# A change to a kernel

A Trainium2 kernel in raw Bass. Each change is traced through the code before it is run; then its result is given, and at the end why.

## The inputs

From the reference program:

~~~python
kernel_name = 'mk_gnn_resnorm_d4_gnn_r8_03eb74'
~~~

The reference program's inputs, by name, type and shape:

~~~text
x: float32 [1250, 1024]
src: int32 [21250]
dst: int32 [21250]
edge_type_8: int32 [21250]
L0_gnn_W: float32 [1024, 1024]
L0_gnn_b: float32 [1024]
L1_gnn_W_self0: float32 [1024, 1024]
L1_gnn_W_neigh0: float32 [1024, 1024]
L1_gnn_b0: float32 [1024]
L1_gnn_W_self1: float32 [1024, 1024]
L1_gnn_W_neigh1: float32 [1024, 1024]
L1_gnn_b1: float32 [1024]
L2_gnn_rms_w: float32 [1024]
L2_gnn_W_down: float32 [1024, 256]
L2_gnn_Wl: float32 [256, 256]
L2_gnn_Wr: float32 [256, 256]
L2_gnn_att: float32 [4, 64]
L2_gnn_W_up: float32 [256, 1024]
L3_gnn_weight: float32 [8, 1024, 1024]
L3_gnn_root: float32 [1024, 1024]
L3_gnn_bias: float32 [1024]
L3_gnn_w_gate: float32 [2048, 1024]
L3_gnn_b_gate: float32 [1024]
~~~

## The kernel

This version passes the check below. Parts that the changes do not touch are left out, as marked.

~~~python
from contextlib import ExitStack
import concourse.bass as bass
from concourse import mybir
F32 = mybir.dt.float32
F32R = mybir.dt.float32r
F16 = mybir.dt.float16
I32 = mybir.dt.int32
ALU = mybir.AluOpType
ACT = mybir.ActivationFunctionType
AX = mybir.AxisListType
N = 1250
D = 1024
NT = 10
EP = 128
ET = 167
E_LAST = 41
NREL = 8
ROWS = [128] * 9 + [98]
# ... lines 19 to 24 left out
RMS_EPS = 1e-6
# ... lines 26 to 29 left out
NX, NL, NZ, NB, NPT, NA, LAG = 4, 4, 7, 3, 11, 3, 5
# ... lines 31 to 56 left out
        self.h, self.step, self.n, self.at, self.total = h, step, 0, {}, 0
    def tick(self, *key):
        self.n += self.step
        self.at[key] = self.n
        return self.h, self.step
    def __call__(self, *key):
        return self.h, self.at[key] if Signal.counted else self.at.get(key, 0)
    def now(self):
        return self.h, self.n
class Banks:
# ... lines 67 to 79 left out
    def at(self, *key):
        return self.tiles[self.of.get(key, 0)]
    def taken_out(self, signal, *key):
        h, step = signal.tick("bank", *key)
        self.out[key] = signal.now()
        return h, step
# ... lines 86 to 88 left out
    def wait_ge(self, h, v):
        if v > self.seen.get(h, 0):
            self.seen[h] = v
            self.e.wait_ge(h, v)
class Rehearsal:
    def op(self, *a, **k):
        return self
    wait_ge = then_inc = dma_start = indirect_dma_start = matmul = transpose = activation = mul = memset = op
# ... lines 97 to 102 left out
def program(nc, x, xt, src, dst, ety, w0, b0, ws0, wn0, bb0, ws1, wn1, bb1, rmsw, wdown, wl, wr, att, wup, wupt,
            wrel, wslab, root, bias, wgate, bgate, out):
    ctx = ExitStack()
    with ctx:
        def at(name, shape, dt, kb):
            return nc.alloc_sbuf_tensor_at(name, shape, dt, offset=BASE + int(kb * KB))
        def dram(name, shape, dt=F32):
            return nc.dram_tensor(name, shape, dt, kind="Internal").ap()
        T0 = [dram(f"T0_{i}", (TPAD, N)) for i in range(3)]
        TR = dram("TR", (RPAD, N))
        EM = dram("EM", (TPAD, N * 4))
        X1 = dram("X1", (N, D))
# ... lines 115 to 121 stand in the diff
        XL = dram("XL", (N, 256))
        XR = dram("XR", (N, 256))
        UD = dram("UD", (NBR, N, D))
        VD = dram("VD", (NBR, 2, 128, D))
        XD = dram("XD", (2, 128, NT, D), F16)
        UP = dram("UP", (128, 2, 8, 256))
# ... lines 128 to 132 left out
        def landed(name):
            s = Signal(ctx.enter_context(nc.semaphore(name)), 16)
            signals.append(s)
            return s
        P, V, A, G = steps("tensor_done"), steps("vector_done"), steps("scalar_done"), steps("gpsimd_done")
# ... lines 138 to 141 left out
        slab_in, bd_out = [landed(f"slab_in{i}") for i in range(5)], landed("bd_out")
        x_in, x1_out = [landed(f"x_in{i}") for i in range(NX)], [landed(f"x1_out{i}") for i in range(NX)]
        w_in, t_out = [landed(f"w_in{i}") for i in range(2)], [landed(f"t_out{i}") for i in range(5)]
        t_in, h_in = [landed(f"t_in{i}") for i in range(5)], [landed(f"h_in{i}") for i in range(NL)]
        z_in, x2_out = [landed(f"z_in{i}") for i in range(NZ)], [landed(f"x2_out{i}") for i in range(NZ)]
        rf_in, vf_out = [landed(f"rf_in{i}") for i in range(6)], [landed(f"vf_out{i}") for i in range(3)]
        up_in, up_out = landed("up_in"), landed("up_out")
        wd_in, xl_out, ed_out = landed("wd_in"), landed("xl_out"), landed("ed_out")
        w2_in, wut_in = [landed(f"w2_in{i}") for i in range(3)], landed("wut_in")
        xw_out, ww_out = [landed(f"xw_out{i}") for i in range(3)], [landed(f"ww_out{i}") for i in range(2)]
        slab_w, u_out = [landed(f"slab_w{i}") for i in range(6)], [landed(f"u_out{i}") for i in range(NU)]
# ... lines 153 to 159 stand in the diff
        tr_in, w3_in = [landed(f"tr_in{i}") for i in range(NA)], [landed(f"w3_in{i}") for i in range(3)]
        xs_in, out_put = [landed(f"xs_in{i}") for i in range(3)], [landed(f"out_put{i}") for i in range(8)]
        psum = Banks([ctx.enter_context(nc.psum_tensor(f"ps{i}", [128, 512], F32)) for i in range(8)], P.h)
# ... lines 163 to 165 left out
        zero_w = at("zero_w", [128, N], F32, 200.46875)
        bc = at("bc", [128, D], F32, 3)
# ... lines 168 to 173 stand in the diff
        tt = [at(f"tt{i}", [128, 256], F32, 11.75 + i) for i in range(5)]
        trash_i = at("trash_i", [128, 2], I32, 17.5)
# ... lines 176 to 182 left out
        dis = at("dis", [128, 10], F32, 18.03125)
        dinv = at("dinv", [128, 10], F32, 18.09375)
        rms = at("rms", [128, 10], F32, 18.15625)
        t10 = at("t10", [128, 10], F32, 18.21875)
        mvb = at("mvb", [128, NT, 2], F32, 18.28125)
        rsd = at("rsd", [128, NT], F32, 18.375)
        vpe = at("vpe", [128, NT], F32, 18.4375)
# ... lines 190 to 192 left out
        O = 19.5
# ... lines 194 to 231 left out
        ed = at("ed", [128, NT, 4], F32, O + 187.5)
# ... lines 233 to 247 left out
        sc = at("sc", [128, NREL], F32, 17.40625)
        smx = at("smx", [128, NREL + 1], F32, 17.4375)
# ... lines 250 to 256 stand in the diff
        gT = at("gT", [128, 2, N], F32, O + 80)
# ... lines 258 to 264 stand in the diff
        ml16 = at("ml16", [128, 8, 640], F16, mid + 20)
        whl16 = [at(f"whl16{i}", [128, 2, 8, 128], F16, O + (105, 113, 172.25)[i]) for i in range(3)]
# ... lines 267 to 298 left out
        heads = [(i, h) for i in range(NT) for h in range(4)]
# ... lines 300 to 304 left out
        def four(ps, r):
            return ps[:, :].rearrange("p (m c) -> p m c", m=4)[:, :, 0:r]
        def tensor(pe):
# ... lines 308 to 317 left out
            def equal_keys(n, ts):
                ps = psum.take("eq", n, ts[0], n=5)
                w.wait_ge(*V("key"))
                w.wait_ge(*G("const"))
# ... lines 322 to 357 left out
            sum_of(ps[:, 0:256], [(onesf[:, 0:1].broadcast_to([128, 128]), upt[:, k, :]) for k in range(8)]).then_inc(*P.tick("wmean"))
# ... lines 359 to 487 left out
            for g in range(BH):
                tall = TALL[g]
                for m0 in (0, tall // 2):
                    for m in range(m0, m0 + tall // 2):
                        psum.take("u", g, m)
                    for k in range(8):
                        t = sl[(8 * g + k) % NS]
                        w.wait_ge(*V("slab", 8 * g + k))
                        for m in range(m0, m0 + tall // 2):
# ... lines 497 to 510 left out
                            elif m == tall - 1:
                                i.then_inc(*P.tick("slab", 8 * g + k))
                P.at["slab", 8 * g + 7] = P.at["u", g, tall - 1]
# ... lines 514 to 523 stand in the diff
                    turn(ps, [(ps[0:ROWS[k], 128 * m:128 * m + r], pb[s][0:r, 128 * k:128 * k + ROWS[k]], ident[0:r, 0:r])
                              for m, k in enumerate(groups_of(k0))]).then_inc(*P.tick("pt", i, h, k0))
                def weighted_sum(g):
                    i, h = heads[g]
                    r = ROWS[i]
                    if h == 0:
                        psum.take("att", i, b=6 + i % 2)
                        w.wait_ge(*psum.empty("att", i))
                    w.wait_ge(*A("pt", i, h))
                    w.wait_ge(*V("pt", i, h))
                    sum_of(psum.at("att", i)[0:r, 65 * h:65 * h + 65],
                           [(pt[(3 * g + k // 4) % NPT][0:ROWS[k], k % 4, 0:r], xlx[0:ROWS[k], k, h, :])
                            for k in range(NT)]).then_inc(*P.tick("att", i, h))
# ... lines 537 to 697 left out
        def rsqrt(dve, w, y, v, t, *key):
            w.wait_ge(*A("sqrt", *key))
            dve.reciprocal(y, y).then_inc(*V.tick())
            w.wait_ge(*V.now())
            dve.tensor_tensor(t, v, y, ALU.mult).then_inc(*V.tick())
            w.wait_ge(*V.now())
            dve.tensor_tensor(t, t, y, ALU.mult).then_inc(*V.tick())
            w.wait_ge(*V.now())
            dve.tensor_scalar(out=t, in0=t, scalar1=-0.5, scalar2=1.5, op0=ALU.mult, op1=ALU.add).then_inc(*V.tick())
            w.wait_ge(*V.now())
            dve.tensor_tensor(y, y, t, ALU.mult).then_inc(*V.tick("rsqrt", *key))
# ... lines 709 to 719 left out
        def vector(dve):
# ... lines 721 to 762 left out
                dve.tensor_tensor(adr[:, n, s], ef[:, n, s], key[:, n, s], ALU.add).then_inc(*V.tick("adr", n, ts[-1]))
# ... lines 764 to 879 left out
            for d in TURN_D:
                r = ROWS[d]
                for g, (k0, n) in ((0, (0, 4)), (1, (4, 4)), (2, (8, 1)), (2, (9, 1))):
                    o = am[0:ROWS[k0], k0:k0 + n, 128 * d:128 * d + r]
                    if g == 1:
                        w.wait_ge(*P("am", d, g))
                        dve.tensor_copy(o, four(psum.at("am", d, g), r)).then_inc(*psum.taken_out(V, "am", d, g))
                    if k0 <= d < k0 + n:
                        if g == 1:
                            w.wait_ge(*V.now())
                        else:
                            w.wait_ge(*A("am", d, k0))
# ... lines 892 to 894 left out
            w_turn = [0]
            def low_weights(layer, n, q):
                for m in range(2):
# ... lines 898 to 901 left out
                    dve.tensor_tensor(wb[n][:, 1, :, c], wp[a][:, :, :], wb[n][:, 0, :, c].bitcast(F32),
                                      ALU.subtract).then_inc(*V.tick("wp", w_turn[0] - 1))
# ... lines 904 to 912 left out
            def finish_inner(q, i):
# ... lines 914 to 921 left out
                dve.scalar_tensor_tensor(out=tt[a][0:r, :], in0=ps[0:r, 256:512], scalar=dinv[0:r, i:i + 1], in1=tt[a][0:r, :],
                                         op0=ALU.mult, op1=ALU.add).then_inc(*psum.taken_out(V, "so", 0, q, i))
# ... lines 924 to 929 left out
            def finish_outer(q, i):
# ... lines 931 to 940 left out
                dve.scalar_tensor_tensor(out=o, in0=ps[0:r, 256:512], scalar=dinv[0:r, i:i + 1], in1=o, op0=ALU.mult,
                                         op1=ALU.add).then_inc(*psum.taken_out(V, "so", 1, q, i))
# ... lines 943 to 952 left out
            w.wait_ge(*bd_out("bd"))
            for layer in range(2):
# ... lines 955 to 959 left out
                for q in range(4):
# ... lines 961 to 974 left out
                    for i in range(NT):
# ... lines 976 to 979 left out
                        if i == 3 and q < 3:
# ... lines 981 to 988 stand in the diff
                    dve.tensor_tensor(wd[:, :, :], wd[:, :, :], rw[:, :, None].broadcast_to([128, 8, 256]),
                                      ALU.mult).then_inc(*V.tick("wd"))
# ... lines 991 to 1003 stand in the diff
                w.wait_ge(*s("last"))
# ... lines 1005 to 1011 left out
            for i in range(NT):
                r, ps = ROWS[i], psum.at("xlr", i)
                w.wait_ge(*P("xlr", i))
                dve.tensor_scalar(out=xlx[0:r, i, :, 0:64], in0=ps[0:r, 0:256].rearrange("p (h d) -> p h d", h=4),
                                  scalar1=rms[0:r, i:i + 1], scalar2=None, op0=ALU.mult).then_inc(*V.tick())
# ... lines 1017 to 1023 left out
            for i0, i1 in ((0, 5), (5, 9), (9, 10)):
                r, m = ROWS[i0], i1 - i0
                zz_ = zg[0:r, i0:i1, :] if i1 < 10 else zg9[0:r, :, :]
                zf = zz_.rearrange("p m f -> p (m f)")
                w.wait_ge(*V.now())
                for i in range(i0, i1):
                    dve.tensor_tensor(zz_[:, i - i0, :].rearrange("p (h d) -> p h d", h=4), xlx[0:r, i, :, 0:64],
                                      xrn[0:r, i, :].rearrange("p (h d) -> p h d", h=4), ALU.add).then_inc(*V.tick())
                w.wait_ge(*V.now())
                dve.scalar_tensor_tensor(out=zf, in0=zf, scalar=0.2, in1=zf, op0=ALU.mult, op1=ALU.max).then_inc(*V.tick())
# ... lines 1034 to 1044 stand in the diff
                w.wait_ge(*s("last"))
            def beside(n):
                pv, a = psum.at("wat", n)[:, 0:256].rearrange("p (g c) -> p g c", g=2), n % 2
                w.wait_ge(*A("wb_t", n))
                dve.tensor_tensor(wb_t[a][:, 1, :, :], pv, wb_t[a][:, 0, :, :].bitcast(F32), ALU.subtract).then_inc(
                    *psum.taken_out(V, "wat", n))
# ... lines 1051 to 1061 left out
            for b, t0 in enumerate(range(0, ET, NB)):
# ... lines 1063 to 1065 left out
                zl_, zr_, to = gl[a][:, 0:m, :], gr[a][:, 0:m, :], ee[:, t0:t0 + m, :].rearrange("p m h -> p (m h)")
# ... lines 1067 to 1071 left out
                                         op1=ALU.max).then_inc(*V.tick())
                w.wait_ge(*V.now())
# ... lines 1074 to 1080 stand in the diff
                    if SPLIT2[n] == b and n >= 3:
                        low2(n)
# ... lines 1083 to 1087 left out
            dve.tensor_reduce(out=smx[:, 0:NBR], in_=wmx[:, :].rearrange("p (r q) -> p r q", r=NBR), axis=AX.X,
                              op=ALU.max).then_inc(*V.tick())
# ... lines 1090 to 1107 stand in the diff
                w.wait_ge(*P("att", i, 3))
                dve.tensor_scalar(out=rd[0:r, a, :], in0=pv[:, :, 64], scalar1=1e-16, scalar2=None, op0=ALU.add).then_inc(*V.tick())
# ... lines 1110 to 1112 left out
                t = psum.taken_out(V, "att", i)
                V.at["gn", i] = V.n
                dve.tensor_tensor(gn[0:r, i, :].rearrange("p (h d) -> p h d", h=4), pv[:, :, 0:64],
                                  rd[0:r, a, :, None].broadcast_to([r, 4, 64]), ALU.mult).then_inc(*t)
            w.wait_ge(*P("wat", 15))
# ... lines 1118 to 1126 stand in the diff
                if 3 * g + 2 >= NPT:
                    w.wait_ge(*P("att", *heads[(3 * g + 2 - NPT) // 3]))
                dve.tensor_copy(pt[n][0:128, 0:1, 0:r], four(ps, r)[0:128, 0:1]).then_inc(*V.tick())
# ... lines 1130 to 1139 stand in the diff
            V.at["s9",] = V.n
            w.wait_ge(*P("s9"))
            w.wait_ge(*A("s9"))
            w.wait_ge(*A("gT", 9))
            for s in em_in:
# ... lines 1145 to 1174 left out
            dve.tensor_reduce(out=smx[0:NREL, NREL:], in_=psum.at("smx")[0:NREL, 0:128], axis=AX.X, op=ALU.max).then_inc(
# ... lines 1176 to 1181 left out
            for h in range(2):
                for o in range(8):
                    n = 8 * h + o
                    if h == 1 and o == 0:
                        w.wait_ge(*P("sc"))
                        dve.tensor_copy(sc[:, :], psum.at("sc")[:, 0:NREL]).then_inc(*psum.taken_out(V, "sc"))
# ... lines 1188 to 1393 left out
        def scalar(act):
            w = Waits(act)
            def root_of(y, v, vector_step, *key):
                w.wait_ge(*vector_step)
                act.activation(y, v, ACT.Sqrt).then_inc(*A.tick("sqrt", *key))
# ... lines 1399 to 1451 left out
            for i in range(NT):
# ... lines 1453 to 1455 left out
                act.activation(zt[a][0:r, :], zt[a][0:r, :], ACT.Identity, scale=rsd[0:r, i:i + 1],
                               bias=nmr[0:r, i:i + 1]).then_inc(*A.tick("x1", i))
# ... lines 1458 to 1464 left out
            for d in TURN_D:
                r = ROWS[d]
                w.wait_ge(*P("am", d, 0))
                act.activation(am[:, 0:4, 128 * d:128 * d + r], four(psum.at("am", d, 0), r), ACT.Copy).then_inc(
# ... lines 1469 to 1474 left out
                act.activation(am[0:98, 9:10, 128 * d:128 * d + r], four(psum.at("am", d, 2), r)[0:98, 1:2],
                               ACT.Copy).then_inc(*t)
            A.at["am",] = A.n
            w_turn = [0]
            def high_weights(layer, n, q):
                for m in range(2):
                    a = w_turn[0] % 2
                    w.wait_ge(*w_in[a](w_turn[0]))
                    if m == 0:
                        if layer == 0 and q == 0:
                            w.wait_ge(*P("am", 5 if n == 0 else 7, 2))
                            w.wait_ge(*bd_out("bd"))
# ... lines 1487 to 1508 left out
            def normalise_x2(i):
                r, a = ROWS[i], i % NZ
                w.wait_ge(*V("rs2", i))
                act.activation(zl[a][0:r, :], zl[a][0:r, :], ACT.Identity, scale=rsd[0:r, i:i + 1],
                               bias=nmr[0:r, i:i + 1]).then_inc(*A.tick("x2", i))
# ... lines 1514 to 1561 left out
            for i in range(NT):
                turned_rows("x2T", i, True)
# ... lines 1564 to 1572 stand in the diff
                    act.activation(xd[:, o, c0:c0 + cn], psum.at("xd", c, o)[:, 0:cn], ACT.Copy).then_inc(
                        *psum.taken_out(A, "xd", c, o))
# ... lines 1575 to 1581 stand in the diff
                    w.wait_ge(*P("wat", n - 3))
                elif n == 2:
# ... lines 1584 to 1596 left out
            for i in range(NT):
                r, a0 = ROWS[i], 128 * i * (N + 1)
                w.wait_ge(*V("ed", i))
                act.dma_start(diag[a0:a0 + (r - 1) * (N + 1) + 1:N + 1, :], ed[0:r, i, :]).then_inc(*ed_out.tick("last"))
            for s in t_out:
                w.wait_ge(*s("last"))
            def high_slab(q):
                if q < 2:
                    w.wait_ge(*V("ed", 9))
                elif q < 4:
                    w.wait_ge(*xl_out("last"))
                    w.wait_ge(*V("ed", 9))
# ... lines 1609 to 1617 left out
            def put_u(g, m):
# ... lines 1619 to 1625 left out
                act.activation(ue[a][0:rm, :], psum.at("u", g, m)[0:rm, :], ACT.Copy).then_inc(*t)
# ... lines 1627 to 1631 left out
            for n in range(16):
# ... lines 1633 to 1637 left out
                act.activation(wa_t[:, :], psum.at("wa", n)[:, 0:256], ACT.Copy).then_inc(*psum.taken_out(A, "wa", n))
                A.at["wa_t", n] = A.n
                for c, (c0, cn) in enumerate(CH):
# ... lines 1641 to 1644 left out
                    act.activation(xw_t[c][:, 0:cn], psum.at("xw", n, c)[:, 0:cn], ACT.Copy).then_inc(*t)
# ... lines 1646 to 1675 left out
                s.at["last",] = s.n
            act.activation(t10[:, 0:1], onesf[:, 0:1], ACT.Exp).then_inc(*A.tick())
# ... lines 1678 to 1701 stand in the diff
                    w.wait_ge(*P("gT", i - 1))
                    t = psum.taken_out(A, "gT", i - 1)
                    act.activation(gT[:, :, 128 * i - 128:128 * i], psum.at("gT", i - 1)[:, 0:256].rearrange(
                        "p (k c) -> p k c", k=2), ACT.Copy).then_inc(*t)
            w.wait_ge(*P("gT", 9))
            t = psum.taken_out(A, "gT", 9)
            A.at["gT", 9] = A.n
            act.activation(gT[:, :, 1152:1250], psum.at("gT", 9)[:, 0:256].rearrange("p (k c) -> p k c", k=2)[:, :, 0:98],
                           ACT.Copy).then_inc(*t)
# ... lines 1711 to 1724 left out
            def normalise_x3(tiles):
                for q in tiles:
                    r = ROWS[q]
                    w.wait_ge(*V("rs3", q))
                    act.activation(z3[q][0:r, :], z3[q][0:r, :], ACT.Identity, scale=rsd[0:r, q:q + 1],
                                   bias=nmr[0:r, q:q + 1]).then_inc(*A.tick())
# ... lines 1731 to 1743 left out
            for g in range(3):
# ... lines 1745 to 1748 left out
                act.activation(rsb[:, 512 * g:512 * g + u], psum.at("rsb", g)[:, 0:u], ACT.Copy).then_inc(*t)
# ... lines 1750 to 1772 left out
            def load_g(h):
                u = HW[h]
                w.wait_ge(*G("graw", h))
# ... lines 1776 to 1802 left out
            def to_rows(i):
                r, to = ROWS[i], on[i % 2] if i < 5 else on_end[i - 5]
                for j in range(2):
# ... lines 1806 to 1813 left out
                    act.activation(to[0:r, 512 * j:512 * j + 512], psum.at("out", i, j)[0:r, :], ACT.Copy).then_inc(*t)
            def put_out(i0, i1):
                root_of(rsd[:, i0:i1], vpe[:, i0:i1], V("vpe", "rs4", i0), "rs4", i0)
                for i in range(i0, i1):
                    if i % 2:
                        r, to = ROWS[i], on[i % 2] if i < 5 else on_end[i - 5]
                        w.wait_ge(*V("rs4", i0))
                        w.wait_ge(*A.now())
                        act.activation(to[0:r, :], to[0:r, :], ACT.Identity, scale=rsd[0:r, i:i + 1],
                                       bias=nmr[0:r, i:i + 1]).then_inc(*A.tick("outn", i))
# ... lines 1824 to 1847 left out
        def gpsimd(pool):
            w = Waits(pool)
            pool.memset(ei[:, :, :], 0).then_inc(*G.tick("ei"))
            pool.memset(zero_w[:, :], 0.0).then_inc(*G.tick("zero_w"))
            pool.memset(neg[:, :], NEG).then_inc(*G.tick("neg"))
            pool.memset(ident[:, :], 0.0).then_inc(*G.tick("ident"))
            pool.memset(lmask[:, :], 1.0).then_inc(*G.tick("lmask"))
            w.wait_ge(*G("ident"))
            pool.affine_select(out=ident[:, :], in_=ident[:, :], compare_op=ALU.not_equal, fill=1.0, base=0,
                               pattern=[[-1, 128]], channel_multiplier=1).then_inc(*G.tick())
            w.wait_ge(*G("lmask"))
            pool.affine_select(out=lmask[:, :], in_=lmask[:, :], compare_op=ALU.is_gt, fill=0.0, base=0,
                               pattern=[[-1, 128]], channel_multiplier=1).then_inc(*G.tick())
            pool.iota(trash_i[:, 0:1], pattern=[[0, 1]], base=N * N, channel_multiplier=1).then_inc(*G.tick())
            pool.iota(trash_i[:, 1:2], pattern=[[0, 1]], base=NREL * N * N, channel_multiplier=1).then_inc(*G.tick())
            pool.memset(onesf[:, :], 1.0).then_inc(*G.tick("const"))
            w.wait_ge(*V("ef"))
            for n, v in ((1, N), (2, NREL)):
                pool.affine_select(out=ef[:, n, :], in_=ef[:, n, :], compare_op=ALU.is_gt, fill=float(v),
                                   base=ET * (EP - 1) + E_LAST, pattern=[[-1, ET]], channel_multiplier=-ET).then_inc(
# ... lines 1868 to 1873 left out
            for t, n in enumerate(ORDER):
                if n == 0:
                    w.wait_ge(*t0_fill0("t0"))
                else:
                    w.wait_ge(*paced[0]("t0", n))
                    w.wait_ge(*paced[1]("t0", n))
                w.wait_ge(*t0_add[n].now())
                w.wait_ge(*V("adr", 0, min(t // 17 * 17 + 16, ET - 1)))
                add_counts(T0[n], 0, t, TPAD * N - 1).then_inc(*t0_add[n].tick(t))
            for s in t0_add:
# ... lines 1884 to 1893 stand in the diff
                w.wait_ge(*em_put.now())
                pool.indirect_dma_start(
                    out=diag, out_offset=bass.IndirectOffsetOnAxis(ap=adr[:, 0, t:t + 1], axis=0),
                    in_=ee[:, t, :], in_offset=None, bounds_check=TPAD * N - 1, oob_is_err=True).then_inc(*em_put.tick("last"))
            w.wait_ge(*xl_out("last"))
            for t in range(ET):
                a, m = (t // NB) % NG, t % NB
                if t // NB >= NG:
                    w.wait_ge(*V("ee", t // NB - NG))
                for to, table, row in ((gl, XL, 0), (gr, XR, 1)):
                    pool.indirect_dma_start(
                        out=to[a][:, m, :], out_offset=None, in_=table,
                        in_offset=bass.IndirectOffsetOnAxis(ap=ei[:, row, t:t + 1], axis=0)).then_inc(
                        *rows_in[a].tick(t // NB))
                if t >= LAG:
# ... lines 1909 to 1920 stand in the diff
                    w.wait_ge(*V("s9"))
                    w.wait_ge(*A("s9"))
# ... lines 1923 to 1927 left out
            for n in range(16):
# ... lines 1929 to 1932 left out
                pool.tensor_tensor(av, av, rsb[:, 640 * h:640 * h + HW[h]], ALU.mult).then_inc(*G.tick("root", n))
            def load_g(h):
                w.wait_ge(*gd_in("gd", h))
                pool.tensor_tensor(graw[:, :, 0:HW[h]], graw[:, :, 0:HW[h]],
                                   rsb[:, None, 640 * h:640 * h + HW[h]].broadcast_to([128, 2, HW[h]]), ALU.mult).then_inc(
                    *G.tick("graw", h))
            def load_gate(h, o):
# ... lines 1940 to 1948 left out
                pool.tensor_tensor(xa[:, 0:u], xa[:, 0:u], rsb[:, 640 * h:640 * h + u], ALU.mult).then_inc(*G.tick("xs", h, o))
# ... lines 1950 to 1957 left out
        def sync(sp):
            w = Waits(sp)
            def fill(table, value, r0, r1):
                u = value.shape[1]
                n = (r1 - r0) // 128 * (table.shape[1] // u)
                return sp.dma_start(table[r0:r1, :].rearrange("(p a) (b f) -> p (a b) f", p=128, f=u),
                                    value[:, None, :].broadcast_to([128, n, u]), allow_slow_non_contiguous=False)
            def bias_rows(v):
                return sp.dma_start(bc[:, :], v.rearrange("(a n) -> a n", a=1).broadcast_to([128, D]))
            w.wait_ge(*G("ei"))
            for n, a in enumerate((src, dst, ety)):
                whole = ET * (EP - 1)
                sp.dma_start(ei[0:EP - 1, n, :], a[0:whole].rearrange("(p t) -> p t", t=ET)).then_inc(*edges.tick())
                sp.dma_start(ei[EP - 1:EP, n, 0:E_LAST], a[whole:whole + E_LAST].rearrange("(p t) -> p t", p=1)).then_inc(
# ... lines 1972 to 1977 stand in the diff
                if n < 20:
                    i, c = 1 + n // 10, n % 10
                    fill(T0[i], zero_w, 128 * c, 128 * c + 128).then_inc(*s.tick("t0", i))
# ... lines 1981 to 1984 left out
            for c in range(80):
# ... lines 1986 to 1988 left out
                fill(TR, zero_w, 128 * c, 128 * c + 128).then_inc(*f.tick("tr"))
# ... lines 1990 to 1998 left out
            for k in range(NT):
                sp.dma_start(BD[128 * k:128 * k + ROWS[k], :], bp[0:ROWS[k], k, :].bitcast(F32)).then_inc(*bd_out.tick("bd"))
# ... lines 2001 to 2004 left out
            for i in range(NT):
                if i > 0 and i + 3 < NT:
                    w.wait_ge(*P("xT", i - 1, 1))
# ... lines 2008 to 2019 stand in the diff
                    w_turn[0] += 1
# ... lines 2021 to 2072 left out
            for q in range(4):
                for i in range(NT):
                    if q > 0 and i in (1, 4, 7):
                        c = 3 * q - 3 + i // 3
                        w.wait_ge(*G("neg"))
# ... lines 2078 to 2100 left out
            sp.dma_start(rw[:, :], rmsw.rearrange("(k p) -> p k", p=128), allow_slow_non_contiguous=True).then_inc(*wd_in.tick())
# ... lines 2102 to 2139 left out
            for b in range(LAST_B + 1):
# ... lines 2141 to 2148 left out
                for q in range(6, 16 * NBR):
                    if SPLIT_SLAB[q - 6] == b:
# ... lines 2151 to 2181 stand in the diff
                (h, rel), u = HALVES[n], NT * n + k
                c, rk = HW[h], ROWS[k]
# ... lines 2184 to 2187 left out
            def load3(s):
                if s < NW:
                    if s >= 3:
                        w.wait_ge(*V("w3", s - 3))
# ... lines 2192 to 2200 stand in the diff
            w.wait_ge(*V("s9"))
            w.wait_ge(*A("s9"))
            sp.dma_start(GD, gT[:, :, :]).then_inc(*gd_out.tick("gd"))
            sp.dma_start(brel[:, :], bias.rearrange("(k p) -> p k", p=128), allow_slow_non_contiguous=True).then_inc(*bg_in.tick())
            sp.dma_start(bg[:, :], bgate.rearrange("(k p) -> p k", p=128), allow_slow_non_contiguous=True).then_inc(*bg_in.tick("bg"))
# ... lines 2206 to 2341 left out
~~~

## The check

Each version is built for the chip and then run in the instruction-level simulator with its race detector on. The run must end, and the outputs must be finite and agree with the reference within bounds. A version can fail by a data race, a semaphore race, a deadlock, NaN or inf, wrong values, a read of memory that it has not written, or a refusal by the build. The simulator fills memory that was never written with NaN and refuses most reads of bytes that still belong to an earlier tile.

## Change 1, to the kernel above

~~~diff
--- before.py
+++ after.py
@@ -115,7 +115,7 @@
         X2 = dram("X2", (N, D))
         HD = dram("HD", (N, D))
         ZD = dram("ZD", (N, D))
-        BD = dram("BD", (N, N))
+        BD = dram("BD", (N + 1, N))
         XW = dram("XW", (2, 8, 128, N))
         WW = dram("WW", (2, 8, 128, 2, 2, 128))
         GD = dram("GD", (128, 2, N))
@@ -153,7 +153,8 @@
         u_in, v_in, xd_out, xd_in = [landed(f"u_in{i}") for i in range(4)], landed("v_in"), landed("xd_out"), landed("xd_in")
         xd_first = [landed(f"xd_first{i}") for i in range(2)]
         rows_in, em_put = [landed(f"rows_in{i}") for i in range(NG)], landed("em_put")
-        em_in, bd_in = [landed(f"em_in{i}") for i in range(2)], [landed(f"bd_in{i}") for i in range(2)]
+        dg_in = landed("dg_in")
+        em_in, cg_in = [landed(f"em_in{i}") for i in range(3)], landed("cg_in")
         wu_in, x2_in, bg_in, acc_in = landed("wu_in"), landed("x2_in"), landed("bg_in"), landed("acc_in")
         sx_in = landed("sx_in")
         ws_in, gd_out, gd_in = [landed(f"ws_in{i}") for i in range(6)], landed("gd_out"), landed("gd_in")
@@ -168,6 +169,8 @@
         ei = at("ei", [EP, 3, ET], I32, 7)
         cnt = at("cnt", [EP, 2, ET], F32, 9)
         adr = at("adr", [EP, 2, ET], I32, 10.375)
+        cg = at("cg", [EP, ET], F32, 9)
+        dg = at("dg", [128, NT], F32, 17.96875)
         ef = at("ef", [EP, 3, ET], F32, 11.75)
         key = at("key", [EP, 2, ET], F32, 13.75)
         dup = at("dup", [EP, 2, ET], F32, 15.125)
@@ -250,7 +253,10 @@
         gl = [at(f"gl{i}", [EP, NB, 256], F32, O + 129 + NB * i) for i in range(NG)]
         gr = [at(f"gr{i}", [EP, NB, 256], F32, O + 139 + NB * i) for i in range(NG)]
         ee = at("ee", [EP, ET, 4], F32, O + 184.5)
-        eb = [at(f"eb{i}", [128, N, 4], F32, O + 19.75 * i) for i in range(2)]
+        eb = [at(f"eb{i}", [128, N, 4], F32, O + (0, 19.75, 90)[i]) for i in range(3)]
+        m1 = at("m1", [128, 625, 4], F32, O + 110)
+        m2 = at("m2", [128, 313, 4], F32, O + 119.875)
+        m3 = at("m3", [128, 157, 4], F32, O + 124.875)
         pb = [at(f"pb{i}", [128, N], F32, O + 40 + 4.90625 * i) for i in range(6)]
         pt = [at(f"pt{i}", [128, 4, 128], F32, O + 128 + 2 * i) for i in range(NPT)]
         gn = at("gn", [128, NT, 256], F32, O + 160.25)
@@ -258,7 +264,6 @@
         wu = at("wu", [128, 2, D], F32, O + 180.25)
         mx = at("mx", [128, 2, 4], F32, O + 69.5)
         rd = at("rd", [128, 2, 4], F32, O + 69.5625)
-        nb = [at(f"nb{i}", [128, N], F32, 1 + 5 * i) for i in range(2)]
         z3 = [at(f"z3{i}", [128, D], F32, O + 4 * i) for i in range(NT)]
         back, mid = (O + 40, O) if NBR % 2 == 0 else (O, O + 40)
         mh16 = at("mh16", [128, 8, 640], F16, mid)
@@ -514,10 +519,7 @@
             P.at["s8",] = P.n
             for g, (i, h) in enumerate(heads):
                 r, s = ROWS[i], (4 * i + h) % 6
-                if h < 3:
-                    w.wait_ge(*G("weighed", i, h))
-                else:
-                    w.wait_ge(*V("weighed", i, h))
+                w.wait_ge(*A("exp", i, h))
                 for k0 in range(3):
                     ps = psum.take("pt", i, h, k0, n=6)
                     w.wait_ge(*psum.empty("pt", i, h, k0))
@@ -981,8 +983,18 @@
                             low_weights(layer, 0, q + 1)
                     if q < 3:
                         low_weights(layer, 1, q + 1)
+            w.wait_ge(*V.now())
+            dve.tensor_tensor(t10[:, :], rsd[:, :], rsd[:, :], ALU.mult).then_inc(*V.tick())
+            w.wait_ge(*V.now())
+            dve.tensor_tensor(t10[:, :], t10[:, :], mvb[:, :, 1], ALU.mult).then_inc(*V.tick())
+            w.wait_ge(*V.now())
+            dve.tensor_scalar(out=vpe[:, :], in0=t10[:, :], scalar1=RMS_EPS, scalar2=None, op0=ALU.add).then_inc(*V.tick("rmsv"))
             for i in range(NT):
                 turned_rows("x2T", i)
+                if i == 5:
+                    rsqrt(dve, w, rms[:, :], vpe[:, :], t10[:, :], "rms")
+                    w.wait_ge(*cg_in("cg"))
+                    dve.tensor_scalar(out=cg[:, :], in0=cg[:, :], scalar1=1.0, scalar2=None, op0=ALU.max).then_inc(*V.tick("cg"))
                 if i == 3:
                     w.wait_ge(*wd_in("atb"))
                     w.wait_ge(*P("so", 1, 3, 9))
@@ -991,13 +1003,6 @@
                     w.wait_ge(*A("wds"))
                     dve.tensor_tensor(wds[:, 1, :, :], wd[:, :, :], wds[:, 0, :, :].bitcast(F32),
                                       ALU.subtract).then_inc(*V.tick("wds"))
-            w.wait_ge(*V.now())
-            dve.tensor_tensor(t10[:, :], rsd[:, :], rsd[:, :], ALU.mult).then_inc(*V.tick())
-            w.wait_ge(*V.now())
-            dve.tensor_tensor(t10[:, :], t10[:, :], mvb[:, :, 1], ALU.mult).then_inc(*V.tick())
-            w.wait_ge(*V.now())
-            dve.tensor_scalar(out=vpe[:, :], in0=t10[:, :], scalar1=RMS_EPS, scalar2=None, op0=ALU.add).then_inc(*V.tick("rmsv"))
-            rsqrt(dve, w, rms[:, :], vpe[:, :], t10[:, :], "rms")
             w.wait_ge(*V.now())
             w.wait_ge(*P("x2T", 9, 1))
             for s in x2_out:
@@ -1034,11 +1039,15 @@
                 w.wait_ge(*V.now())
                 dve.tensor_tensor(zz_, zz_, atb[0:r, None, :].broadcast_to([r, m, 256]), ALU.mult).then_inc(*V.tick())
                 w.wait_ge(*V.now())
+                dve.tensor_reduce(out=ed[0:r, i0:i1, :].rearrange("p m h -> p (m h)"),
+                                  in_=zz_.rearrange("p m (h d) -> p (m h) d", h=4), axis=AX.X, op=ALU.add).then_inc(*V.tick())
+                w.wait_ge(*V.now())
+                w.wait_ge(*A("dg"))
                 t = V.tick("ed")
                 for i in range(i0, i1):
                     V.at["ed", i] = V.n
-                dve.tensor_reduce(out=ed[0:r, i0:i1, :].rearrange("p m h -> p (m h)"),
-                                  in_=zz_.rearrange("p m (h d) -> p (m h) d", h=4), axis=AX.X, op=ALU.add).then_inc(*t)
+                dve.tensor_tensor(ed[0:r, i0:i1, :], ed[0:r, i0:i1, :], dg[0:r, i0:i1, None].broadcast_to([r, m, 4]),
+                                  ALU.add).then_inc(*t)
             low2(2)
             dve.memset(ones_h[:, :], 1.0).then_inc(*V.tick("ones_h"))
             for s in (*t_out, *t_in):
@@ -1074,7 +1083,11 @@
                 dve.tensor_tensor(zl_, zr_, atb[0:EP, None, :].broadcast_to([EP, m, 256]), ALU.mult).then_inc(*V.tick())
                 w.wait_ge(*V.now())
                 dve.tensor_reduce(out=to, in_=zl_.rearrange("p m (h d) -> p (m h) d", h=4), axis=AX.X,
-                                  op=ALU.add).then_inc(*V.tick("ee", b))
+                                  op=ALU.add).then_inc(*V.tick())
+                w.wait_ge(*V.now())
+                w.wait_ge(*A("cg"))
+                dve.tensor_tensor(ee[:, t0:t0 + m, :], ee[:, t0:t0 + m, :], cg[:, t0:t0 + m, None].broadcast_to([EP, m, 4]),
+                                  ALU.add).then_inc(*V.tick("ee", b))
                 for n in range(16):
                     if SPLIT_WA[n] == b:
                         beside(n)
@@ -1090,18 +1103,28 @@
             dve.tensor_reduce(out=smx[:, NBR:NREL], in_=wmx2[:, :].rearrange("p (r q) -> p r q", q=16), axis=AX.X,
                               op=ALU.max).then_inc(*V.tick("smx"))
             V.at["s8",] = V.n
-            def maxima(i, h):
+            def maxima0(h):
+                r = ROWS[0]
+                w.wait_ge(*em_in[0](0))
+                dve.tensor_reduce(out=mx[0:r, 0, h:h + 1], in_=eb[0][0:r, :, h], axis=AX.X, op=ALU.max,
+                                  negate=True).then_inc(*V.tick("mx", 0, h))
+            def maxima(i):
                 r, a = ROWS[i], i % 2
-                w.wait_ge(*em_in[a](i))
+                w.wait_ge(*em_in[i % 3](i))
+                w.wait_ge(*V.now())
+                dve.tensor_tensor(m1[0:r, :, :], eb[i % 3][0:r, 0:625, :], eb[i % 3][0:r, 625:1250, :], ALU.max).then_inc(*V.tick())
+                w.wait_ge(*V.now())
+                dve.tensor_tensor(m2[0:r, :, :], m1[0:r, 0:313, :], m1[0:r, 312:625, :], ALU.max).then_inc(*V.tick())
+                w.wait_ge(*V.now())
+                dve.tensor_tensor(m3[0:r, :, :], m2[0:r, 0:157, :], m2[0:r, 156:313, :], ALU.max).then_inc(*V.tick())
+                w.wait_ge(*V.now())
                 if i >= 2:
                     w.wait_ge(*A("exp", i - 2, 3))
-                dve.tensor_reduce(out=mx[0:r, a, h:h + 1], in_=eb[a][0:r, :, h], axis=AX.X, op=ALU.max,
-                                  negate=True).then_inc(*V.tick("mx", i, h))
-            def weigh_late(i):
-                r, a, n = ROWS[i], i % 2, (4 * i + 3) % 6
-                w.wait_ge(*A("exp", i, 3))
-                w.wait_ge(*bd_in[a](i))
-                dve.tensor_tensor(pb[n][0:r, :], pb[n][0:r, :], nb[a][0:r, :], ALU.mult).then_inc(*V.tick("weighed", i, 3))
+                t = V.tick("mx", i, 0)
+                for h in range(4):
+                    V.at["mx", i, h] = V.n
+                dve.tensor_reduce(out=mx[0:r, a, :], in_=m3[0:r, :, :].rearrange("p s h -> p h s"), axis=AX.X, op=ALU.max,
+                                  negate=True).then_inc(*t)
             def normalise(i):
                 r, a = ROWS[i], i % 2
                 pv = psum.at("att", i)[0:r, 0:260].rearrange("p (h c) -> p h c", h=4)
@@ -1118,9 +1141,14 @@
             for s in (xl_out, ed_out, *xw_out, *ww_out):
                 w.wait_ge(*s("last"))
             for h in range(4):
-                maxima(0, h)
+                maxima0(h)
             for g, (i, h) in enumerate(heads):
                 r = ROWS[i]
+                n = (3 * g + 1) % NPT
+                w.wait_ge(*P("pt", i, h, 1))
+                if 3 * g + 1 >= NPT:
+                    w.wait_ge(*P("att", *heads[(3 * g + 1 - NPT) // 3]))
+                dve.tensor_copy(pt[n][:, :, 0:r], four(psum.at("pt", i, h, 1), r)).then_inc(*psum.taken_out(V, "pt", i, h, 1))
                 n = (3 * g + 2) % NPT
                 ps = psum.at("pt", i, h, 2)
                 w.wait_ge(*P("pt", i, h, 2))
@@ -1130,10 +1158,8 @@
                 t = psum.taken_out(V, "pt", i, h, 2)
                 V.at["pt", i, h] = V.n
                 dve.tensor_copy(pt[n][0:98, 1:2, 0:r], four(ps, r)[0:98, 1:2]).then_inc(*t)
-                if h == 1:
-                    weigh_late(i)
-                if i + 1 < NT:
-                    maxima(i + 1, h)
+                if i + 1 < NT and h == 0:
+                    maxima(i + 1)
                 if h == 2 and i > 0:
                     normalise(i - 1)
             normalise(9)
@@ -1564,9 +1590,16 @@
                 if i + NZ < NT:
                     w.wait_ge(*z_in[i]("z", i + NZ))
                     normalise_x2(i + NZ)
+                if i == 1:
+                    root_of(rms[:, :], vpe[:, :], V("rmsv"), "rms")
                 if i == 3:
                     w.wait_ge(*V("wd"))
                     copy(wds[:, 0, :, :], wd[:, :, :], "wds")
+                if i == 7:
+                    w.wait_ge(*dg_in("dg"))
+                    act.activation(dg[:, :], dg[:, :], ACT.Ln).then_inc(*A.tick("dg"))
+                    w.wait_ge(*V("cg"))
+                    act.activation(cg[:, :], cg[:, :], ACT.Ln).then_inc(*A.tick("cg"))
                 for c, o in {6: ((0, 0), (0, 1), (1, 0), (1, 1)), 9: ((2, 0), (2, 1))}.get(i, ()):
                     c0, cn = CH[c]
                     w.wait_ge(*P("xd", c, o))
@@ -1575,7 +1608,6 @@
             A.at["xd",] = A.n
             for s in x2_out:
                 s.at["last",] = s.n
-            root_of(rms[:, :], vpe[:, :], V("rmsv"), "rms")
             def high2(n):
                 w.wait_ge(*w2_in[n % 3](n))
                 if n >= 3:
@@ -1678,24 +1710,25 @@
             A.at["s8",] = A.n
             def exponentials(i, h):
                 r, a, n = ROWS[i], i % 2, (4 * i + h) % 6
-                w.wait_ge(*em_in[a](i))
+                w.wait_ge(*em_in[i % 3](i))
                 w.wait_ge(*V("mx", i, h))
                 if 4 * i + h >= 6:
                     w.wait_ge(*P("pt", *heads[4 * i + h - 6], 2))
-                act.activation(pb[n][0:r, :], eb[a][0:r, :, h], ACT.Exp, bias=mx[0:r, a, h:h + 1]).then_inc(*A.tick("exp", i, h))
+                if h % 2:
+                    w.wait_ge(*G("apart", i, h))
+                act.activation(pb[n][0:r, :], pb[n][0:r, :] if h % 2 else eb[i % 3][0:r, :, h], ACT.Exp, bias=mx[0:r, a, h:h + 1]).then_inc(*A.tick("exp", i, h))
             w.wait_ge(*V("ee", LAST_B))
             for h in range(3):
                 exponentials(0, h)
             for g, (i, h) in enumerate(heads):
                 r = ROWS[i]
-                for k0 in range(2):
-                    n = (3 * g + k0) % NPT
-                    w.wait_ge(*P("pt", i, h, k0))
-                    if 3 * g + k0 >= NPT:
-                        w.wait_ge(*P("att", *heads[(3 * g + k0 - NPT) // 3]))
-                    t = psum.taken_out(A, "pt", i, h, k0)
-                    A.at["pt", i, h] = A.n
-                    act.activation(pt[n][:, :, 0:r], four(psum.at("pt", i, h, k0), r), ACT.Copy).then_inc(*t)
+                n = 3 * g % NPT
+                w.wait_ge(*P("pt", i, h, 0))
+                if 3 * g >= NPT:
+                    w.wait_ge(*P("att", *heads[(3 * g - NPT) // 3]))
+                t = psum.taken_out(A, "pt", i, h, 0)
+                A.at["pt", i, h] = A.n
+                act.activation(pt[n][:, :, 0:r], four(psum.at("pt", i, h, 0), r), ACT.Copy).then_inc(*t)
                 if g + 3 < len(heads):
                     exponentials(*heads[g + 3])
                 if h == 3 and i > 0:
@@ -1884,10 +1917,18 @@
                 s.at["last",] = s.n
             for f in tr_fill:
                 w.wait_ge(*f("tr"))
+            def times(t):
+                w.wait_ge(*bd_out("bd"))
+                pool.indirect_dma_start(
+                    out=cg[:, t:t + 1], out_offset=None, in_=BD.rearrange("a b -> (a b)").rearrange("(c d) -> c d", d=1),
+                    in_offset=bass.IndirectOffsetOnAxis(ap=adr[:, 0, t:t + 1], axis=0)).then_inc(*cg_in.tick("cg"))
             for t in range(ET):
                 w.wait_ge(*tr_add.now())
                 w.wait_ge(*V("adr", 1, min(t // 34 * 34 + 33, ET - 1)))
                 add_counts(TR, 1, t, RPAD * N - 1).then_inc(*tr_add.tick("last"))
+                for c in range(*((t - 20, t - 19) if t < 147 else (2 * t - 167, 2 * t - 165))):
+                    if c >= 0:
+                        times(c)
             def put_logits(t):
                 w.wait_ge(*V("ee", t // NB))
                 w.wait_ge(*ed_out("last"))
@@ -1909,12 +1950,13 @@
                     put_logits(t - LAG)
             for t in range(ET - LAG, ET):
                 put_logits(t)
-            for i, h in heads:
-                if h < 3:
-                    r, a, n = ROWS[i], i % 2, (4 * i + h) % 6
-                    w.wait_ge(*A("exp", i, h))
-                    w.wait_ge(*bd_in[a](i))
-                    pool.tensor_tensor(pb[n][0:r, :], pb[n][0:r, :], nb[a][0:r, :], ALU.mult).then_inc(*G.tick("weighed", i, h))
+            for g, (i, h) in enumerate(heads):
+                if h % 2:
+                    r = ROWS[i]
+                    w.wait_ge(*em_in[i % 3](i))
+                    if g >= 6:
+                        w.wait_ge(*P("pt", *heads[g - 6], 2))
+                    pool.tensor_copy(pb[g % 6][0:r, :], eb[i % 3][0:r, :, h]).then_inc(*G.tick("apart", i, h))
             for n in range(16):
                 if n == 0:
                     w.wait_ge(*P("s9"))
@@ -1972,6 +2014,7 @@
                     *edges.tick("edges"))
             w.wait_ge(*G("zero_w"))
             fill(T0[0], zero_w, 0, TPAD).then_inc(*t0_fill0.tick("t0"))
+            sp.dma_start(BD[N:N + 1, :], zero_w[0:1, :]).then_inc(*bd_out.tick())
             for n in range(36):
                 s = paced[n % 2]
                 w.wait_ge(*s.now())
@@ -2008,12 +2051,20 @@
                     w.wait_ge(*x1_out[(i - 1) % NX](i - 1))
                     load_x(i + 3)
             w_turn = [0]
+            def load_loops():
+                w.wait_ge(*V("rsqrt", "dis"))
+                for i in range(NT):
+                    a0, r = 128 * i * (N + 1), ROWS[i]
+                    sp.dma_start(dg[0:r, i:i + 1], BD.rearrange("a b -> (a b)").rearrange("(c d) -> c d", d=1)[
+                        a0:a0 + (r - 1) * (N + 1) + 1:N + 1, :], allow_slow_non_contiguous=True).then_inc(*dg_in.tick("dg"))
             def load_weights(layer, n, q):
                 for m in range(2):
                     a = w_turn[0] % 2
                     if w_turn[0] < 2:
                         w.wait_ge(*P("am", 9, 2))
                         w.wait_ge(*bd_out("bd"))
+                        if w_turn[0] == 0:
+                            load_loops()
                     else:
                         w.wait_ge(*V("wp", w_turn[0] - 2))
                     sp.dma_start(wp[a][:, :, :], sage_weights[layer][n][2 * q + m]).then_inc(*w_in[a].tick(w_turn[0]))
@@ -2151,31 +2202,22 @@
                         load_slab(q)
                 load_piece(PIECES[b][-1] + 1)
             def load_logits(i):
-                r, a = ROWS[i], i % 2
-                if i >= 2:
-                    w.wait_ge(*A("exp", i - 2, 3))
+                r, a = ROWS[i], i % 3
+                if i >= 3:
+                    w.wait_ge(*A("exp", i - 3, 3))
                 sp.dma_start(eb[a][0:r, :, :], EM[128 * i:128 * i + r, :].rearrange("p (s h) -> p s h", h=4)).then_inc(
                     *em_in[a].tick(i))
-            def load_counts_of(i):
-                r, a = ROWS[i], i % 2
-                if i >= 2:
-                    w.wait_ge(*G("weighed", i - 2, 2))
-                    w.wait_ge(*V("weighed", i - 2, 3))
-                sp.dma_start(nb[a][0:r, :], BD[128 * i:128 * i + r, :]).then_inc(*bd_in[a].tick(i))
             w.wait_ge(*P("s8"))
             w.wait_ge(*V("s8"))
             w.wait_ge(*A("s8"))
             for s in (xl_out, ed_out, *xw_out, *ww_out, *u_out):
                 w.wait_ge(*s("last"))
             w.wait_ge(*em_put("last"))
-            for i in range(2):
+            for i in range(3):
                 load_logits(i)
-            for i in range(2):
-                load_counts_of(i)
             sp.dma_start(wu[:, :, :], wup.rearrange("(k p) n -> p k n", p=128)).then_inc(*wu_in.tick("wu"))
-            for i in range(2, NT):
+            for i in range(3, NT):
                 load_logits(i)
-                load_counts_of(i)
             for s in em_in:
                 s.at["last",] = s.n
             def load_tr(n, k):
@@ -2192,9 +2234,11 @@
                     else:
                         w.wait_ge(*P("y3", NBR - 1, 9, 1))
                     sp.dma_start(wraw[s % 3][:, :, :], tiles3[s]).then_inc(*w3_in[s % 3].tick(s))
-            w.wait_ge(*A("exp", 8, 3))
-            for i in range(NT):
-                if i == 4:
+            w.wait_ge(*A("exp", 7, 3))
+            for i in (5, 6, 7, 8, 9, 0, 1, 2, 3, 4):
+                if i == 9:
+                    w.wait_ge(*A("exp", 8, 3))
+                elif i == 0:
                     w.wait_ge(*A("exp", 9, 3))
                 sp.dma_start(z3[i][0:ROWS[i], :], X2[128 * i:128 * i + ROWS[i], :]).then_inc(*x2_in.tick("x2"))
             w.wait_ge(*P("s9"))
~~~

### Trace

1. Hunks in order.
 - `BD` gains row N; semaphores `dg_in`, `cg_in` and a third `em_in` appear, and `bd_in` goes.
 - `cg` at 9 KB and `dg` at 17.96875 are added, with a third `eb` at O+90 and `m1`, `m2`, `m3` at O+110 to O+127; `nb` goes.
 - TensorE waits on `A("exp")` instead of "weighed".
 - VectorE computes `rms` earlier, clamps `cg`, adds `dg` to `ed` and `cg` to `ee`, takes row maxima by halving, and copies `pt` group 1.
 - ScalarE takes `Ln` of `dg` and `cg`, and odd heads' Exp runs in place in `pb`.
 - GpSimd gathers `cg` during the TR adds and copies odd heads into `pb`.
 - Sync zeroes the BD row, loads `dg`, rotates `eb` over three slots and reorders `z3`.

2. Is the arithmetic the same? Before, each weight was exp(logit) times `BD`. Now ln(count) is added to the logit: `ee` += ln(`cg`), and `ed` += ln(`dg`) on the diagonal. Softmax is unchanged by the move of the maximum. Non-edges depend on `NEG` alone, and exp gives 0 there, as `BD` did. A self edge overwrites its diagonal entry after `ed_out("last")` and carries the ln of the same BD cell.

3. Are the gather indices in bounds? Padding has `ef[:, 1]` = N, and trash addresses start at N*N with one per channel, so the top is N*N+127. BD now holds N*N+1250 cells. The extra row is written by `sp.dma_start(BD[N:N + 1, :], zero_w[0:1, :])`, after `G("zero_w")`. It reads zero, `ALU.max` with 1.0 makes it 1, and Ln gives 0. `bd_out` now totals 11*16 = 176. The "bd" key is ticked last, so `times` waits for all eleven DMAs. Closed.

4. Does `times` cover every column? For t = 20, c = 0; t = 146 gives c = 126; t = 147 gives 127 and 128; t = 166 gives 165 and 166. All 167 columns are covered. The bytes are 668 from 9 KB, which is exactly `cnt[:, 0, :]`. The concurrent TR adds use index 1, taken as `cnt[:, 1, :]`, which starts at byte 668. The T0 adds must have finished for BD to exist, and `bd_out` is waited on. Closed.

5. Is `dg` fully written? `load_loops` fills `dg[0:r, i:i + 1]`, so partitions 98 to 127 of column 9 are not loaded, yet `act.activation(dg[:, :], dg[:, :], ACT.Ln)` reads them. The consumer reads only `dg[0:r, ...]`, so these lanes never reach `ed`. What lies in those bytes depends on declarations in lines 176 to 182, which are left out. `load_loops` waits on `V("rsqrt", "dis")`, which suits an earlier holder of these bytes used until `dis` was formed, but that holder is not printed. The printed lines do not show an unwritten read; this stays the main risk.

6. Is the early `rms` ordered? `rsd` and `mvb` must be final before the x2T loop. That loop is printed whole and contains no "rs2" step, so the statistics precede it. ScalarE at i = 1 waits `V("rmsv")`, ticked before the loop. VectorE at i = 5 waits for that sqrt and for `cg_in`; ScalarE at i = 7 waits `V("cg")` from i = 5. At i = 3 VectorE waits for "wds", which ScalarE gives at its own i = 3 after `V("wd")`. There is no cycle. `cg_in` needs the GpSimd gathers, and these need `bd_out`, issued by sync well before; the TR fills come earlier still in sync's order. VectorE's additions read `cg` and `dg` after `A("cg")` and `A("dg")`. Closed.

7. Space at O: `eb` is 20000 bytes, 19.53 KB. Slots run 0 to 19.53, 19.75 to 39.28 and 90 to 109.53. `gT` ends at 89.77. `m1` is 10000 bytes and ends at 119.77; `m2` is 5008 and ends at 124.77; `m3` is 2512 and ends at 127.33; `pt` begins at 128. `pb` ends below `mx` at 69.5. Printed tiles are disjoint. Earlier tenants of 90 to 127 are left out; sync loads `eb` after all three `s8` waits, and the writes of `m1` follow `em_in`.

8. The maxima: 625 pairs; then 0:313 with 312:625; then 0:157 with 156:313. Overlap by one is harmless for max, and every row is covered. `V.now()` stands before each step, which the Trainium skill asks for between dependent VectorE operations (VectorE: DVE Perf Modes). `mx[a]` is rewritten after `A("exp", i - 2, 3)`. All operands are SBUF on the same start quadrant.

9. `eb` reuse: `load_logits(i)` waits `A("exp", i - 3, 3)`. Could a GpSimd copy still read the slot? Exp of head 3 waits `G("apart", i, 3)`, and head 1's Exp waits for its own copy. VectorE's reads precede "mx", which every Exp waits for. Closed on all three readers.

10. `pb` reuse: GpSimd writes `pb[g % 6]` after `P("pt", *heads[g - 6], 2)`, the last group of three on TensorE. g = 7 (i = 1, h = 3) uses slot 1 after heads[1] is turned. Exp in place waits for "apart". TensorE then waits `A("exp")`, which replaces both removed waits. The first GpSimd write follows `em_in[0](0)`, hence `s8`.

11. Deadlock in the attention loop? VectorE at g = (i, 0) does `maxima(i + 1)`, needing exp(i-1, 3) and the `em_in` of i + 1. ScalarE first needs mx(i+1) for exp(i+1, 0) at g = (i, 1), after that. `em_in` for i = 3 needs exp(0, 3), issued at ScalarE's g = 0, and `maxima(3)` comes at (2, 0). The `pt` banks are released by ScalarE for group 0 and VectorE for groups 1 and 2, each `taken_out`. The sum waits for `A("pt")` and for `V("pt")`, whose tick is the last copy. No cycle.

12. `z3`: tiles 5 to 8 span O+20 to O+36, inside `eb[1]`, whose last user is i = 7; the wait is exp(7, 3). Tile 9 waits for exp(8, 3). Tiles 0 to 4 span O to O+20, mostly `eb[0]` with i = 9, and wait for exp(9, 3). The one key "x2" covers every tile, so the order does not matter.

13. Weighing: every printed access closes. The riskiest new one in the printed lines is the shared `eb` slot with GpSimd as a reader, closed by `w.wait_ge(*G("apart", i, h))` ahead of the Exp that sync waits on. The tail lanes of `dg` remain a doubt over an unprinted tenant. The forecast is a pass, with a read of unwritten or non-finite lanes in `dg` as the likeliest miss.

Verdict before the run: it passes the check (chance of passing: 73 in 100).

### Result

The version read memory that it had not written, or went out of bounds.

~~~text
RuntimeError: Attempt to read data for sbuf tensor dg_58 (id: 15) accessed memory that's potentially conflicting with
  - deg_74 (line 108, 
~~~

## Trying a fix

Step 5 left this open. The message, cut after "line 108,", names `dg_58` as read and `deg_74` as the other holder, so the left-out holder is likely the one assumed there. The whole-tile `Ln` must be limited to loaded lanes; `cg` is gathered whole.

~~~diff
--- before.py
+++ after.py
@@ -1598,5 +1598,6 @@
                 if i == 7:
                     w.wait_ge(*dg_in("dg"))
-                    act.activation(dg[:, :], dg[:, :], ACT.Ln).then_inc(*A.tick("dg"))
+                    act.activation(dg[:, 0:9], dg[:, 0:9], ACT.Ln).then_inc(*A.tick())
+                    act.activation(dg[0:98, 9:10], dg[0:98, 9:10], ACT.Ln).then_inc(*A.tick("dg"))
                     w.wait_ge(*V("cg"))
                     act.activation(cg[:, :], cg[:, :], ACT.Ln).then_inc(*A.tick("cg"))
~~~

Both `Ln` calls now read exactly what `load_loops` writes: nine columns of 128 lanes and 98 lanes of column 9. The key "dg" sits on the second call, so its count covers both. VectorE reads only `dg[0:r, ...]`. No bytes are added. The remaining risk is a fault that the first one hid, such as an unprinted tenant below the third `eb`, `m1`, `m2` or `m3`, or the order of the `cg` gathers. Chance of passing: 80 in 100.

The patched version passed the check.

The run confirms that the whole-tile `Ln` was the refused read and that nothing behind it fails this check; the patched version was not run on a chip. The patch removes the refused read: the calls read the 1250 cells that the ten loads write. No value that a printed line uses changes, so by the printed code the patch only quiets the check. It gives up no overlap and no part of the change, and costs one more ScalarE instruction. That the left-out holder is the one of step 5 remains a guess, on which the patch does not rest.

## Why change 1 failed

The rule that decides comes from the check's text: most reads of bytes that still belong to an earlier tile are refused, and this `Ln` was, although no printed later line uses the values. Before the change `dg` did not exist, so no printed line read these bytes under that name.

On a chip the stale lanes would probably do nothing: ScalarE evaluates per element, and the one printed consumer uses `dg[0:r, ...]`, so the extra lanes never reach `ed`. The whole-tile `Ln` also writes those lanes, so this rests on `deg` having no later reader, and its uses are in left-out lines. By the printed code, only the checker objects; not run on a chip.

The trace in hindsight. Step 5 found the place but left it open as a risk on a false ground. It said "The printed lines do not show an unwritten read". They do: `sp.dma_start(dg[0:r, i:i + 1]` is the only printed writer before the `Ln`, `ROWS` ends in 98, and the `Ln` takes `dg[:, :]`. The step made the verdict hang on the earlier holder. Under the check either case fails for this `Ln`: most reads of an earlier tile's bytes are refused, as this one was, and a read of memory that the version has not written is itself a listed failure. The 0:r bound of the consumers settles the values, not the read.

Step 13 then weighed this as a doubt instead of as the failure. Its "every printed access closes" is false for this `Ln`; its likeliest miss was the right one. Step 7's "Printed tiles are disjoint" is also false as written: `whl16` has slots of 4 KB at O+105 and O+113, inside the bytes of the third `eb` and of `m1`, and `z3` lies over the first two `eb` slots, as step 12 says. Such tiles must be kept apart in time. For `whl16` the lines that do so are left out; the passing run reports no fault there. The bound in step 7 that `pb` ends below `mx` at 69.5 holds: 40 + 6 × 4.90625 = 69.4375.

To carry over. When a new tile is loaded by `ROWS`-bounded slices and then processed whole, compare the written cells with the read cells; if nothing else writes the extra lanes of a short last block, most reads of them fail this check even if no consumer uses them.
